# Second-layernorm prologue moved two slots earlier onto its own buffer, with the weight-quantisation steps reordered in the slots and in the first FFN block

A Trainium2 kernel in raw Bass, reviewed for correctness before it was run.

## The reference

~~~python
import numpy as np
import jax
import jax.numpy as jnp
def _softmax(x, axis=-1):
    return jax.nn.softmax(x, axis=axis)
def _gelu(x):
    return jax.nn.gelu(x, approximate=True)
def _silu(x):
    return jax.nn.silu(x)
def _sigmoid(x):
    return jax.nn.sigmoid(x)
def _layernorm(x, axis=-1, eps=1e-05):
    m = jnp.mean(x, axis=axis, keepdims=True)
    v = jnp.var(x, axis=axis, keepdims=True)
    return (x - m) / jnp.sqrt(v + eps)
def _scatter_add(tgt, idx, src, axis=0):
    return tgt.at[idx].add(src)
def _segment_sum(src, seg, n):
    return jax.ops.segment_sum(src, seg, n)
kernel_name = 'mk_xattn_ffn_d1_seqx_r4_6b01bd'
def setup_inputs(seed: int=0):
    np.random.seed(seed)
    _w = jnp.asarray
    def _rec_inputs():
        import jax
        import jax.numpy as jnp
        _rk = jax.random.key(seed)
        x = -0.0005207 + 1.001 * jax.random.normal(jax.random.fold_in(_rk, 1), (16, 128, 512), jnp.float32)
        _lenS = 128 - jax.random.randint(jax.random.fold_in(_rk, 7), (16,), 0, max(1, 128 // 4) + 1, jnp.int32)
        _lenS2 = 128 - jax.random.randint(jax.random.fold_in(_rk, 8), (16,), 0, max(1, 128 // 4) + 1, jnp.int32)
        _ctx_2048P = jax.random.normal(jax.random.fold_in(_rk, 11), (16, 16, 512), jnp.float32)
        _ctx_2048c = jax.random.dirichlet(jax.random.fold_in(_rk, 511), 0.3 * jnp.ones((16,), jnp.float32), (16, 128))
        _ctx_2048t = jnp.einsum('bsk,bkd->bsd', _ctx_2048c, _ctx_2048P)
        _ctx_2048t = _ctx_2048t * jax.lax.rsqrt(jnp.mean(jnp.square(_ctx_2048t)) + 1e-12) * 0.953939
        ctx_2048 = -0.000514642 + 1.00011 * (_ctx_2048t + 0.3 * jax.random.normal(jax.random.fold_in(_rk, 611), (16, 128, 512), jnp.float32))
        return (x, ctx_2048)
    x, ctx_2048 = _rec_inputs()
    def _L0_xattn_setup():
        import jax, jax.numpy as jnp
        import numpy as np
        from math import sqrt
        key = jax.random.key(seed)
        kq, kk, kv = jax.random.split(key, 3)
        B, D, N = (8, 128, 512)
        Q = jax.random.normal(kq, (B, D, N), dtype=jnp.float32)
        K = jax.random.normal(kk, (B, D, N), dtype=jnp.float32)
        V = jax.random.normal(kv, (B, D, N), dtype=jnp.float32)
        return {'Q': Q, 'K': K, 'V': V}
    _L0_xattn_all = _L0_xattn_setup()
    _L0_xattn_in = {k: v for k, v in _L0_xattn_all.items() if k in ()}
    del _L0_xattn_all
    def _L0_ffn_setup():
        import jax, jax.numpy as jnp
        import numpy as np
        GROUP_SIZE = 64
        def ternary_quant(w_fp32, g=GROUP_SIZE):
            w = w_fp32.astype(jnp.bfloat16)
            w_g = w.reshape(-1, g)
            scale = jnp.clip(jnp.mean(jnp.abs(w_g), axis=-1, keepdims=True), 1e-08, None)
            q = jnp.clip(jnp.round(w_g / scale), -1, 1)
            w_hat = (q * scale).reshape(w.shape)
            return w + jax.lax.stop_gradient(w_hat - w)
        def rms_norm(x):
            eps = jnp.finfo(x.dtype).eps.astype(jnp.float32)
            xf = x.astype(jnp.float32)
            inv = jax.lax.rsqrt(jnp.mean(xf * xf, axis=-1, keepdims=True) + eps)
            return (xf * inv).astype(x.dtype)
        key = jax.random.key(seed)
        k1, k2, k3 = jax.random.split(key, 3)
        B, S, D = (2, 512, 512)
        H = 4 * D
        x = jax.random.normal(k1, (B, S, D), dtype=jnp.float32).astype(jnp.bfloat16)
        w_gate_up = jax.random.normal(k2, (2 * H, D), dtype=jnp.float32) * 0.02
        w_proj = jax.random.normal(k3, (D, H), dtype=jnp.float32) * 0.02
        return {'x': x, 'w_gate_up': w_gate_up, 'w_proj': w_proj}
    _L0_ffn_all = _L0_ffn_setup()
    _L0_ffn_in = {k: v for k, v in _L0_ffn_all.items() if k in ('w_gate_up', 'w_proj')}
    del _L0_ffn_all
    return {'x': x, 'ctx_2048': ctx_2048, 'L0_ffn_w_gate_up': _L0_ffn_in['w_gate_up'], 'L0_ffn_w_proj': _L0_ffn_in['w_proj']}
def reference(x, ctx_2048, L0_ffn_w_gate_up, L0_ffn_w_proj):
    import jax
    import jax.numpy as jnp
    def _L0_xattn_ref(Q, K, V):
        import jax, jax.numpy as jnp
        import numpy as np
        from math import sqrt
        dk = Q.shape[1]
        x = jnp.einsum('bdn,bdm->bnm', Q, K) / sqrt(dk)
        score = jax.nn.sigmoid(x)
        out = jnp.einsum('bvn,bnm->bvm', V, score)
        return out
    def _L0_ffn_ref(x, w_gate_up, w_proj):
        import jax, jax.numpy as jnp
        import numpy as np
        GROUP_SIZE = 64
        def ternary_quant(w_fp32, g=GROUP_SIZE):
            w = w_fp32.astype(jnp.bfloat16)
            w_g = w.reshape(-1, g)
            scale = jnp.clip(jnp.mean(jnp.abs(w_g), axis=-1, keepdims=True), 1e-08, None)
            q = jnp.clip(jnp.round(w_g / scale), -1, 1)
            w_hat = (q * scale).reshape(w.shape)
            return w + jax.lax.stop_gradient(w_hat - w)
        def rms_norm(x):
            eps = jnp.finfo(x.dtype).eps.astype(jnp.float32)
            xf = x.astype(jnp.float32)
            inv = jax.lax.rsqrt(jnp.mean(xf * xf, axis=-1, keepdims=True) + eps)
            return (xf * inv).astype(x.dtype)
        wq_gu = ternary_quant(w_gate_up)
        gu = jnp.einsum('bsd,hd->bsh', x, wq_gu)
        gate, up = jnp.split(gu, 2, axis=-1)
        h = jax.nn.silu(gate) * up
        hn = rms_norm(h)
        wq_p = ternary_quant(w_proj)
        return jnp.einsum('bsh,dh->bsd', hn, wq_p)
    x = x + _L0_xattn_ref(_layernorm(x, axis=-1), ctx_2048, ctx_2048)
    x = x + _L0_ffn_ref(_layernorm(x, axis=-1), L0_ffn_w_gate_up, L0_ffn_w_proj)
    return x
_drawn_inputs = setup_inputs
def setup_inputs(seed=0):
    import zlib
    import numpy as np
    out = dict(_drawn_inputs(seed))
    spreads = {}
    factors = {}
    for name, (base, spread) in spreads.items():
        noise = np.random.default_rng([zlib.crc32(name.encode()), seed]).standard_normal(out[name].shape)
        drawn = base * np.exp(spread * noise) if base else spread * noise
        out[name] = jnp.asarray(drawn.astype(out[name].dtype))
    for name, factor in factors.items():
        out[name] = (out[name] * factor).astype(out[name].dtype)
    return out
~~~

## The kernel before

This version passed the check below.

~~~python
from contextlib import ExitStack
import concourse.bass as bass
from concourse import mybir
F32 = mybir.dt.float32
F32R = mybir.dt.float32r
F16 = mybir.dt.float16
BF16 = mybir.dt.bfloat16
U32 = mybir.dt.uint32
ALU = mybir.AluOpType
ACT = mybir.ActivationFunctionType
AX = mybir.AxisListType
P = 128
GROUP = 64
X_SCALE = 2048.0
BF16_1E8 = 1.0011717677116394e-08
LN_EPS = 1e-5
RMS_EPS = 2.0 ** -23
def wait(engine, semaphore, value):
    if isinstance(value, int) and value <= 0:
        return
    engine.wait_ge(semaphore, value)
def alone(engine, semaphore, value, made, count):
    engine.wait_ge(made, count)
    wait(engine, semaphore, value)
def row(tensor, i):
    if isinstance(i, int):
        return tensor[:, i, :]
    return tensor[:, bass.ds(i, 1), :].rearrange("p a n -> p (a n)")
def xattn_ffn(nc, x, ctx, w_gate_up, w_proj, out):
    B, S, D = x.shape
    H = w_proj.shape[1]
    KD = D // P
    HC = H // P
    TILES = B
    TPB = 4
    BLOCKS = TILES // TPB
    TOK = TPB * P
    W_COLS = 2 * D
    GPS = W_COLS // GROUP
    GU_STEPS = 2 * H // P // 2
    PER_J = 4
    NJ = HC // PER_J
    LAST = B - 1
    LN2_AT = B - TPB
    assert S == P and D == 512 and H == 4 * D and GU_STEPS == B
    with ExitStack() as stack:
        def sb(name, shape, dt, at=stack):
            return at.enter_context(nc.sbuf_tensor(name, shape, dt))
        def psum(name, shape, dt):
            return stack.enter_context(nc.psum_tensor(name, shape, dt))
        def sem(name):
            return stack.enter_context(nc.semaphore(name))
        X1 = sb("X1", [P, TILES, D], F32)
        WT = sb("WT", [P, 2 * H // P, D], BF16)
        x2T = sb("x2T", [P, 2 * TPB, 2 * D], F16)
        normed = [sb(f"normed{i}", [P, D], F32) for i in range(2)]
        x2_parts = sb("x2_parts", [P, 2, D], F16)
        w_in = [sb(f"w_in{i}", [P, W_COLS], BF16) for i in range(2)]
        w_abs = sb("w_abs", [P, W_COLS], BF16)
        w_q = sb("w_q", [P, W_COLS], BF16)
        scale_b = sb("scale_b", [P, W_COLS], BF16)
        half_b = sb("half_b", [P, W_COLS], BF16)
        w_sum = sb("w_sum", [P, GPS], F32)
        w_scale = sb("w_scale", [P, GPS], BF16)
        ident = sb("ident", [P, P], F32)
        ident16 = sb("ident16", [P, P], F16)
        identb = sb("identb", [P, P], BF16)
        ones = sb("ones", [P, 1], F32)
        neg_half = sb("neg_half", [P, TPB], F32)
        stats = sb("stats", [P, 6], F32)
        mean_var = [sb(f"mean_var{i}", [P, 2], F32) for i in range(2)]
        var_eps = [sb(f"var_eps{i}", [P, 1], F32) for i in range(2)]
        rstd = [sb(f"rstd{i}", [P, 1], F32) for i in range(2)]
        stats2 = sb("stats2", [P, 6], F32)
        mean_var2 = sb("mean_var2", [P, 2], F32)
        var_eps2 = sb("var_eps2", [P, 1], F32)
        rstd2 = sb("rstd2", [P, 1], F32)
        mean_sq = sb("mean_sq", [P, TPB], F32)
        inv_rms = sb("inv_rms", [P, TPB], F32)
        with ExitStack() as phase1:
            C = [sb(f"C{i}", [P, D], F32, phase1) for i in range(2)]
            scores = [sb(f"scores{i}", [P, KD, D], F32, phase1) for i in range(2)]
            VT = [sb(f"VT{i}", [P, D], F32, phase1) for i in range(2)]
            q_hi = [sb(f"q_hi{i}", [P, D], F32R, phase1) for i in range(2)]
            q_lo = [sb(f"q_lo{i}", [P, D], F32R, phase1) for i in range(2)]
            k_hi = [sb(f"k_hi{i}", [P, D], F32R, phase1) for i in range(2)]
            k_lo = [sb(f"k_lo{i}", [P, D], F32R, phase1) for i in range(2)]
        with ExitStack() as phase2:
            h_hi = sb("h_hi", [P, HC, TOK], F32R, phase2)
            h_lo = sb("h_lo", [P, HC, TOK], F32R, phase2)
            WpT = sb("WpT", [P, HC, D], F32R, phase2)
            silu = [sb(f"silu{i}", [P, TOK], F32, phase2) for i in range(2)]
            h = [sb(f"h{i}", [P, TOK], F32, phase2) for i in range(2)]
            h_sq = sb("h_sq", [P, TOK], F32, phase2)
            sq_acc = sb("sq_acc", [P, TOK], F32, phase2)
        pair = [psum(f"pair{i}", [P, 2, D], F32) for i in range(2)]
        acc = [psum(f"acc{i}", [P, D], F32) for i in range(2)]
        w_bank = psum("w_bank", [P, 2 * D], BF16)
        x_bank = psum("x_bank", [P, 2 * D], F16)
        attn_out, vt_bank = acc
        ss_bank = w_bank[:, 0:2 * TPB].bitcast(F32)
        x_in = [sem(f"x_in{i}") for i in range(2)]
        ctx_in = [sem(f"ctx_in{i}") for i in range(2)]
        wt_in = [sem(f"wt_in{i}") for i in range(2)]
        out_done = sem("out_done")
        ident_made, consts_made, idents_cast = sem("ident_made"), sem("consts_made"), sem("idents_cast")
        s_stats, var_ready, rstd_ready, q_ready = sem("s_stats"), sem("var_ready"), sem("rstd_ready"), sem("q_ready")
        kh_ready, qh_ready, kl_ready, ql_ready = sem("kh_ready"), sem("qh_ready"), sem("kl_ready"), sem("ql_ready")
        vt_done, vt_ready = sem("vt_done"), sem("vt_ready")
        qk_done, sig_ready, av_done, res_ready = sem("qk_done"), sem("sig_ready"), sem("av_done"), sem("res_ready")
        wsum_ready, wscale_ready, wabs_ready, wb_ready, w_step, w_quant = (
            sem("wsum_ready"), sem("wscale_ready"), sem("wabs_ready"), sem("wb_ready"), sem("w_step"), sem("w_quant"))
        wt_done, wt_ready = sem("wt_done"), sem("wt_ready")
        s_stats2, var2_ready, rstd2_ready, x2_ready = sem("s_stats2"), sem("var2_ready"), sem("rstd2_ready"), sem("x2_ready")
        x2h_ready, x2l_ready, xt_done, xt_ready = sem("x2h_ready"), sem("x2l_ready"), sem("xt_done"), sem("xt_ready")
        gate_done, up_done, silu_ready, h_ready = sem("gate_done"), sem("up_done"), sem("silu_ready"), sem("h_ready")
        hh_ready, hl_ready, sq_ready, acc_ready = sem("hh_ready"), sem("hl_ready"), sem("sq_ready"), sem("acc_ready")
        ss_done, ms_ready, inv_ready = sem("ss_done"), sem("ms_ready"), sem("inv_ready")
        proj_done, out_ready = sem("proj_done"), sem("out_ready")
        FREE = 2
        def batch(dram, b):
            if isinstance(b, int):
                return dram[b]
            return dram[bass.ds(b, 1)].rearrange("a s d -> (a s) d")
        wg_rows = w_gate_up.rearrange("(n t p) d -> n p t d", t=2, p=P)
        wp_rows = w_proj.rearrange("(j p) (f c) -> f j p c", p=P, c=W_COLS)
        WP_STEPS = wp_rows.shape[0] * wp_rows.shape[1]
        STEPS = GU_STEPS + WP_STEPS
        block = stack.enter_context(nc.Block())
        @block.sync
        def _(sp):
            def load(b, p):
                if not isinstance(b, int) or b >= 2:
                    sp.wait_ge(var_ready, b - 1)
                sp.dma_start(row(X1, b), batch(x, b)).then_inc(x_in[p], 16)
                if not isinstance(b, int) or b >= 2:
                    sp.wait_ge(kl_ready, b - 1)
                    sp.wait_ge(vt_done, b - 1)
                sp.dma_start(C[p][:, :], batch(ctx, b)).then_inc(ctx_in[p], 16)
            load(0, 0)
            load(1, 1)
            with sp.Fori(1, B // 2) as i:
                for p in range(2):
                    load(i * 2 + p, p)
            with sp.Fori(0, TILES) as t:
                sp.wait_ge(out_ready, t + 1)
                sp.dma_start(batch(out, t), row(X1, t)).then_inc(out_done, 16)
            sp.wait_ge(out_done, 16 * TILES)
        @block.gpsimd
        def _(pool):
            def load_w(n, p):
                wait(pool, w_quant, n - 1)
                src = wg_rows[n] if isinstance(n, int) else wg_rows[bass.ds(n, 1)].rearrange("a p t d -> (a p) t d")
                pool.dma_start(w_in[p][:, :].rearrange("p (t d) -> p t d", t=2), src).then_inc(wt_in[p], 16)
            def load_wp(j, f):
                wait(pool, w_quant, j * 2 + (GU_STEPS + f - 1))
                src = wp_rows[f, j] if isinstance(j, int) else wp_rows[f, bass.ds(j, 1)].rearrange("a p c -> (a p) c")
                pool.dma_start(w_in[f][:, :], src).then_inc(wt_in[f], 16)
            def rstd_of(b, p):
                pool.wait_ge(var_ready, b + 1)
                nc.gpsimd.tensor_tensor(rstd[p][:, :], var_eps[p][:, :], neg_half[:, 0:1], ALU.pow).then_inc(rstd_ready, 1)
            def low_parts(b, p):
                wait(pool, qk_done, 2 * (b - 1))
                pool.wait_ge(kh_ready, b + 1)
                nc.gpsimd.tensor_tensor(k_lo[p][:, :], C[p][:, :], k_hi[p][:, :].bitcast(F32),
                                        ALU.subtract).then_inc(kl_ready, 1)
                pool.wait_ge(qh_ready, b + 1)
                nc.gpsimd.tensor_tensor(q_lo[p][:, :], normed[p][:, :], q_hi[p][:, :].bitcast(F32),
                                        ALU.subtract).then_inc(ql_ready, 1)
            def rstd2_of(t):
                pool.wait_ge(var2_ready, t + 1)
                nc.gpsimd.tensor_tensor(rstd2[:, :], var_eps2[:, :], neg_half[:, 0:1], ALU.pow).then_inc(rstd2_ready, 1)
            def x2_low(t, p):
                pool.wait_ge(x2h_ready, t + 1)
                nc.gpsimd.tensor_tensor(x2_parts[:, 1, :], normed[p][:, :], x2_parts[:, 0, :],
                                        ALU.subtract).then_inc(x2l_ready, 1)
            load_w(0, 0)
            load_w(1, 1)
            nc.gpsimd.memset(ident[:, :], 0.0).then_inc(ident_made, 1)
            pool.wait_ge(ident_made, 1)
            nc.gpsimd.affine_select(out=ident[:, :], in_=ident[:, :], compare_op=ALU.not_equal, fill=1.0, base=0,
                                    pattern=[[-1, P]], channel_multiplier=1).then_inc(ident_made, 1)
            pool.wait_ge(consts_made, 2)
            rstd_of(0, 0)
            low_parts(0, 0)
            rstd_of(1, 1)
            def slot(b, p):
                if not isinstance(b, int) or b + 1 <= LAST:
                    low_parts(b + 1, 1 - p)
                if not isinstance(b, int) or b + 2 <= LAST:
                    rstd_of(b + 2, p)
                if isinstance(b, int) and b >= LN2_AT:
                    rstd2_of(b - LN2_AT)
                    x2_low(b - LN2_AT, p)
                if not isinstance(b, int) or b + 2 < GU_STEPS:
                    load_w(b + 2, p)
                else:
                    load_wp(0, p)
            slot(0, 0)
            slot(1, 1)
            with pool.Fori(1, LN2_AT // 2) as i:
                slot(i * 2, 0)
                slot(i * 2 + 1, 1)
            for b in range(LN2_AT, B):
                slot(b, b % 2)
            load_wp(1, 0)
            def ffn_block(b):
                first = isinstance(b, int) and b == 0
                last = isinstance(b, int) and b == BLOCKS - 1
                alone(pool, ss_done, b, consts_made, 2)
                nc.gpsimd.memset(sq_acc[:, :], 0.0).then_inc(acc_ready, 1)
                def chunks(j, odd=False, even=False):
                    for cc in range(PER_J):
                        g = b * HC + j * PER_J + cc
                        if first:
                            pool.wait_ge(hh_ready, g + 1)
                            nc.gpsimd.tensor_tensor(row(h_lo, j * PER_J + cc), h[cc % 2][:, :],
                                                    row(h_hi, j * PER_J + cc).bitcast(F32),
                                                    ALU.subtract).then_inc(hl_ready, 1)
                        pool.wait_ge(sq_ready, g + 1)
                        pool.wait_ge(acc_ready, g + b + 1)
                        nc.gpsimd.tensor_tensor(sq_acc[:, :], sq_acc[:, :], h_sq[:, :], ALU.add).then_inc(acc_ready, 1)
                        if cc == 0 and not last:
                            rstd2_of((b + 1) * TPB + j)
                        if cc == 1 and not last:
                            x2_low((b + 1) * TPB + j, 0)
                        if cc == 2 and odd:
                            load_wp(j + 1, 1)
                        if cc == 3 and even:
                            load_wp(j + 2, 0)
                if first:
                    with pool.Fori(0, NJ - 2) as j:
                        chunks(j, True, True)
                    chunks(NJ - 2, True)
                    chunks(NJ - 1)
                else:
                    with pool.Fori(0, NJ) as j:
                        chunks(j)
                pool.wait_ge(ms_ready, b + 1)
                nc.gpsimd.tensor_tensor(inv_rms[:, :], mean_sq[:, :], neg_half[:, :], ALU.pow).then_inc(inv_ready, 1)
            ffn_block(0)
            with pool.Fori(1, BLOCKS - 1) as b:
                ffn_block(b)
            ffn_block(BLOCKS - 1)
        @block.scalar
        def _(act):
            def kq_high(b, p, landed):
                wait(act, qk_done, 2 * (b - 1))
                act.wait_ge(ctx_in[p], landed)
                nc.scalar.activation(k_hi[p][:, :], C[p][:, :], ACT.Copy).then_inc(kh_ready, 1)
                act.wait_ge(q_ready, b + 1)
                nc.scalar.activation(q_hi[p][:, :], normed[p][:, :], ACT.Copy).then_inc(qh_ready, 1)
            def spread_scales(n):
                act.wait_ge(wscale_ready, n + 1)
                wait(act, w_step, n * 4 - 2)
                s = w_scale[:, :].unsqueeze(2).broadcast_to([P, GPS, GROUP])
                nc.scalar.activation(half_b[:, :].rearrange("p (g e) -> p g e", e=GROUP), s, ACT.Copy,
                                     scale=0.5).then_inc(wb_ready, 1)
                nc.scalar.activation(scale_b[:, :].rearrange("p (g e) -> p g e", e=GROUP), s,
                                     ACT.Copy).then_inc(wb_ready, 1)
            def wt_out(n):
                act.wait_ge(wt_done, n + 1)
                dst = WT[:, bass.ds(n * 2, 2), :] if not isinstance(n, int) else WT[:, 2 * n:2 * n + 2, :]
                nc.scalar.activation(dst.rearrange("p a n -> p (a n)"), w_bank[:, :], ACT.Copy).then_inc(wt_ready, 1)
            def x2_high(t, p):
                act.wait_ge(x2_ready, t + 1)
                wait(act, xt_done, t)
                nc.scalar.activation(x2_parts[:, 0, :], normed[p][:, :], ACT.Copy).then_inc(x2h_ready, 1)
            def xt_out(t, at):
                act.wait_ge(xt_done, t + 1)
                nc.scalar.activation(row(x2T, at), x_bank[:, :], ACT.Copy).then_inc(xt_ready, 1)
            kq_high(0, 0, 16)
            spread_scales(0)
            def slot(b, p, half):
                if not isinstance(b, int) or b + 1 <= LAST:
                    kq_high(b + 1, 1 - p, 16 * (half + 1 + p))
                act.wait_ge(vt_done, b + 1)
                wait(act, av_done, b - 1)
                nc.scalar.activation(VT[p][:, :], vt_bank[:, :], ACT.Copy).then_inc(vt_ready, 1)
                for i in range(2):
                    act.wait_ge(qk_done, b * 2 + i + 1)
                    nc.scalar.activation(scores[p][:, 2 * i:2 * i + 2, :], pair[i][:, :, :], ACT.Sigmoid,
                                         scale=float(S) ** -0.5).then_inc(sig_ready, 1)
                spread_scales(b + 1)
                if not isinstance(b, int) or b >= 1:
                    wt_out(b - 1)
                if isinstance(b, int) and b > LN2_AT:
                    xt_out(b - LN2_AT - 1, b - LN2_AT - 1)
                if isinstance(b, int) and b >= LN2_AT:
                    x2_high(b - LN2_AT, p)
            slot(0, 0, 0)
            slot(1, 1, 0)
            with act.Fori(1, LN2_AT // 2) as i:
                slot(i * 2, 0, i)
                slot(i * 2 + 1, 1, i)
            for b in range(LN2_AT, B):
                slot(b, b % 2, b // 2)
            spread_scales(GU_STEPS + 1)
            wt_out(LAST)
            xt_out(TPB - 1, TPB - 1)
            def ffn_block(b, at_next):
                first = isinstance(b, int) and b == 0
                last = isinstance(b, int) and b == BLOCKS - 1
                def chunks(j, more=False):
                    for cc in range(PER_J):
                        g = b * HC + j * PER_J + cc
                        p = cc % 2
                        act.wait_ge(gate_done, g + 1)
                        nc.scalar.activation(silu[p][:, :], pair[p][:, 0, :], ACT.Silu,
                                             scale=1.0 / X_SCALE).then_inc(silu_ready, 1)
                        if first and cc in (1, 3):
                            wp_out(j, cc // 2)
                        act.wait_ge(h_ready, g + 1 + FREE)
                        act.wait_ge(acc_ready, g + b + 1)
                        nc.scalar.activation(h_sq[:, :], h[p][:, :], ACT.Square).then_inc(sq_ready, 1)
                        if more and cc in (1, 3):
                            spread_scales(j * 2 + (GU_STEPS + 2 + cc // 2))
                        if cc == 1 and not last:
                            x2_high((b + 1) * TPB + j, 0)
                        if cc == 3 and not last:
                            xt_out((b + 1) * TPB + j, at_next * TPB + j)
                if first:
                    with act.Fori(0, NJ - 1) as j:
                        chunks(j, True)
                    chunks(NJ - 1)
                else:
                    with act.Fori(0, NJ) as j:
                        chunks(j)
            def wp_out(j, f):
                act.wait_ge(wt_done, j * 2 + (GU_STEPS + f + 1))
                dst = WpT[:, 8 * f:8 * f + 8, bass.ds(j * P, P)]
                nc.scalar.activation(dst, w_bank[:, :].rearrange("p (c d) -> p c d", d=P), ACT.Copy).then_inc(wt_ready, 1)
            ffn_block(0, 1)
            with act.Fori(1, BLOCKS - 1) as b:
                ffn_block(b, b - 1)
            ffn_block(BLOCKS - 1, 0)
        @block.vector
        def _(dve):
            def ln1_stats(b, p, landed):
                dve.wait_ge(x_in[p], landed)
                nc.vector.bn_stats(stats[:, :], row(X1, b)).then_inc(s_stats, 1)
                dve.wait_ge(s_stats, b * 2 + 1)
            def ln1_variance(b, p):
                nc.vector.bn_aggr(mean_var[p][:, :], stats[:, :]).then_inc(s_stats, 1)
                dve.wait_ge(s_stats, b * 2 + 2)
                nc.vector.tensor_scalar(var_eps[p][:, :], mean_var[p][:, 1:2], LN_EPS, None,
                                        ALU.add).then_inc(var_ready, 1)
            def ln1_apply(b, p):
                dve.wait_ge(rstd_ready, b + 1)
                wait(dve, ql_ready, b - 1)
                nc.vector.tensor_scalar(normed[p][:, :], row(X1, b), mean_var[p][:, 0:1], rstd[p][:, :],
                                        ALU.subtract, ALU.mult).then_inc(q_ready, 1)
            def residual(b):
                dve.wait_ge(av_done, b + 1)
                nc.vector.tensor_tensor(row(X1, b), row(X1, b), attn_out[:, :], ALU.add).then_inc(res_ready, 1)
            def group_scales(n, p, landed):
                dve.wait_ge(wt_in[p], landed)
                nc.vector.tensor_reduce(w_sum[:, :], w_in[p][:, :].rearrange("p (g e) -> p g e", e=GROUP), AX.X, ALU.add,
                                        apply_absolute_value=True).then_inc(wsum_ready, 1)
            def round_scales(n):
                dve.wait_ge(wsum_ready, n + 1)
                wait(dve, wb_ready, n * 2)
                nc.vector.tensor_scalar(w_scale[:, :], w_sum[:, :], 1.0 / GROUP, BF16_1E8, ALU.mult,
                                        ALU.max).then_inc(wscale_ready, 1)
            def magnitudes(n, p):
                wait(dve, w_quant, n)
                nc.vector.tensor_scalar(w_abs[:, :].bitcast(U32), w_in[p][:, :].bitcast(U32), 0x7FFF7FFF, None,
                                        ALU.bitwise_and).then_inc(wabs_ready, 1)
            def q_mask(n):
                wait(dve, wt_done, n)
                dve.wait_ge(wb_ready, n * 2 + 1)
                dve.wait_ge(wabs_ready, n + 1)
                nc.vector.tensor_tensor(w_q[:, :], w_abs[:, :], half_b[:, :], ALU.is_gt).then_inc(w_step, 1)
            def q_hat(n):
                dve.wait_ge(wb_ready, n * 2 + 2)
                dve.wait_ge(w_step, n * 4 + 1)
                nc.vector.tensor_tensor(w_q[:, :], w_q[:, :], scale_b[:, :], ALU.mult).then_inc(w_step, 1)
            def q_minus(n):
                dve.wait_ge(w_step, n * 4 + 2)
                nc.vector.tensor_tensor(w_q[:, :], w_q[:, :], w_abs[:, :], ALU.subtract).then_inc(w_step, 1)
            def q_plus(n):
                dve.wait_ge(w_step, n * 4 + 3)
                nc.vector.tensor_tensor(w_q[:, :], w_q[:, :], w_abs[:, :], ALU.add).then_inc(w_step, 1)
            def q_sign(n, p):
                dve.wait_ge(w_step, n * 4 + 4)
                nc.vector.scalar_tensor_tensor(w_q[:, :].bitcast(U32), w_in[p][:, :].bitcast(U32), 0x80008000,
                                               w_q[:, :].bitcast(U32), ALU.bitwise_and,
                                               ALU.bitwise_or).then_inc(w_quant, 1)
            def ln2_stats(t):
                wait(dve, rstd2_ready, t)
                nc.vector.bn_stats(stats2[:, :], row(X1, t)).then_inc(s_stats2, 1)
                dve.wait_ge(s_stats2, t * 2 + 1)
            def ln2_variance(t):
                nc.vector.bn_aggr(mean_var2[:, :], stats2[:, :]).then_inc(s_stats2, 1)
                dve.wait_ge(s_stats2, t * 2 + 2)
                nc.vector.tensor_scalar(var_eps2[:, :], mean_var2[:, 1:2], X_SCALE ** -2, LN_EPS * X_SCALE ** -2,
                                        ALU.mult, ALU.add).then_inc(var2_ready, 1)
            def ln2_apply(t, p):
                dve.wait_ge(rstd2_ready, t + 1)
                wait(dve, x2l_ready, t)
                nc.vector.tensor_scalar(normed[p][:, :], row(X1, t), mean_var2[:, 0:1], rstd2[:, :],
                                        ALU.subtract, ALU.mult).then_inc(x2_ready, 1)
            nc.vector.memset(ones[:, :], 1.0).then_inc(consts_made, 1)
            nc.vector.memset(neg_half[:, :], -0.5).then_inc(consts_made, 1)
            ln1_stats(0, 0, 16)
            ln1_variance(0, 0)
            dve.wait_ge(ident_made, 2)
            nc.vector.tensor_copy(ident16[:, :], ident[:, :]).then_inc(idents_cast, 1)
            nc.vector.tensor_copy(identb[:, :], ident[:, :]).then_inc(idents_cast, 1)
            ln1_apply(0, 0)
            ln1_stats(1, 1, 16)
            ln1_variance(1, 1)
            group_scales(0, 0, 16)
            round_scales(0)
            magnitudes(0, 0)
            def slot(b, p, half):
                if isinstance(b, int) and b > LN2_AT:
                    dve.wait_ge(x2l_ready, b - LN2_AT)
                if not isinstance(b, int) or b + 1 <= LAST:
                    ln1_apply(b + 1, 1 - p)
                if not isinstance(b, int) or b >= 2:
                    residual(b - 2)
                q_mask(b)
                group_scales(b + 1, 1 - p, 16 * (half + 1 + p))
                q_hat(b)
                round_scales(b + 1)
                ahead = not isinstance(b, int) or b + 2 <= LAST
                if ahead:
                    ln1_stats(b + 2, p, 16 * (half + 2))
                q_minus(b)
                if ahead:
                    ln1_variance(b + 2, p)
                if isinstance(b, int) and b >= LN2_AT:
                    ln2_stats(b - LN2_AT)
                q_plus(b)
                if isinstance(b, int) and b >= LN2_AT:
                    ln2_variance(b - LN2_AT)
                q_sign(b, p)
                magnitudes(b + 1, 1 - p)
                if isinstance(b, int) and b >= LN2_AT:
                    dve.wait_ge(ql_ready, b + 1)
                    ln2_apply(b - LN2_AT, p)
            slot(0, 0, 0)
            slot(1, 1, 0)
            with dve.Fori(1, LN2_AT // 2) as i:
                slot(i * 2, 0, i)
                slot(i * 2 + 1, 1, i)
            for b in range(LN2_AT, B):
                slot(b, b % 2, b // 2)
            residual(LAST - 1)
            n = GU_STEPS
            q_mask(n)
            group_scales(n + 1, 1, 16 * ((n + 1) // 2 + 1))
            q_hat(n)
            round_scales(n + 1)
            q_minus(n)
            q_plus(n)
            q_sign(n, 0)
            magnitudes(n + 1, 1)
            residual(LAST)
            dve.wait_ge(sig_ready, 2 * B)
            dve.sem_inc(h_ready, FREE)
            dve.sem_inc(hl_ready, FREE)
            def ffn_block(b):
                first = isinstance(b, int) and b == 0
                last = isinstance(b, int) and b == BLOCKS - 1
                def chunks(j, odd=False, even=False):
                    for cc in range(PER_J):
                        c = j * PER_J + cc
                        g = b * HC + j * PER_J + cc
                        p = cc % 2
                        n = j * 2 + (GU_STEPS + 1 + cc // 2)
                        step = (odd, odd, even, even)[cc]
                        more = step and (cc < 2 and even or cc >= 2)
                        f = 1 - cc // 2
                        if cc == 0 and not last:
                            ln2_stats((b + 1) * TPB + j)
                        dve.wait_ge(silu_ready, g + 1)
                        dve.wait_ge(up_done, g + 1)
                        dve.wait_ge(hl_ready, g + 1)
                        nc.vector.tensor_tensor(h[p][:, :], silu[p][:, :], pair[p][:, 1, :], ALU.mult).then_inc(h_ready, 1)
                        if step and p == 0:
                            q_mask(n)
                        if step and p == 1:
                            q_minus(n)
                        if cc == 0 and not last:
                            ln2_variance((b + 1) * TPB + j)
                        dve.wait_ge(h_ready, g + 1 + FREE)
                        nc.vector.tensor_copy(row(h_hi, c), h[p][:, :]).then_inc(hh_ready, 1)
                        if cc == 1 and not last:
                            ln2_apply((b + 1) * TPB + j, 0)
                        if not first:
                            dve.wait_ge(hh_ready, g + 1)
                            nc.vector.tensor_tensor(row(h_lo, c), h[p][:, :], row(h_hi, c).bitcast(F32),
                                                    ALU.subtract).then_inc(hl_ready, 1)
                        if step and p == 0:
                            q_hat(n)
                            if more:
                                group_scales(n + 1, 1 - f, j * 16 + 16 * ((GU_STEPS + 2 + cc // 2) // 2 + 1))
                                round_scales(n + 1)
                        if step and p == 1:
                            q_plus(n)
                            q_sign(n, f)
                            if more:
                                magnitudes(n + 1, 1 - f)
                if first:
                    with dve.Fori(0, NJ - 1) as j:
                        chunks(j, True, True)
                    chunks(NJ - 1, True)
                else:
                    with dve.Fori(0, NJ) as j:
                        chunks(j)
                dve.wait_ge(ss_done, b + 1)
                nc.vector.tensor_scalar(mean_sq[:, :], ss_bank, 1.0 / H, RMS_EPS * X_SCALE ** 2,
                                        ALU.mult, ALU.add).then_inc(ms_ready, 1)
                dve.wait_ge(inv_ready, b + 1)
                for u in range(TPB):
                    t = b * TPB + u
                    dve.wait_ge(proj_done, t + 1)
                    nc.vector.scalar_tensor_tensor(row(X1, t), acc[u % 2][:, :], inv_rms[:, u:u + 1], row(X1, t),
                                                   ALU.mult, ALU.add).then_inc(out_ready, 1)
            ffn_block(0)
            with dve.Fori(1, BLOCKS - 1) as b:
                ffn_block(b)
            ffn_block(BLOCKS - 1)
        @block.tensor
        def _(pe):
            def transpose_ctx(b, p, landed):
                pe.wait_ge(ctx_in[p], landed)
                wait(pe, vt_ready, b)
                for n in range(KD):
                    last = nc.tensor.transpose(vt_bank[:, n * P:(n + 1) * P], C[p][:, n * P:(n + 1) * P], ident[:, :])
                last.then_inc(vt_done, 1)
            def qk(b, p):
                pe.wait_ge(kl_ready, b + 1)
                pe.wait_ge(ql_ready, b + 1)
                for i in range(2):
                    wait(pe, sig_ready, b * 2 + i - 1)
                    for r in range(2):
                        n = slice((2 * i + r) * P, (2 * i + r + 1) * P)
                        for a, (left, right) in enumerate(((q_hi, k_hi), (q_hi, k_lo), (q_lo, k_hi))):
                            last = nc.tensor.matmul(pair[i][:, r, :], left[p][:, n], right[p][:, :],
                                                    start=(a == 0), stop=(a == 2))
                    last.then_inc(qk_done, 1)
            def transpose_w(n):
                pe.wait_ge(w_quant, n + 1)
                wait(pe, wt_ready, n)
                for k in range(W_COLS // P):
                    last = nc.tensor.transpose(w_bank[:, k * P:(k + 1) * P], w_q[:, k * P:(k + 1) * P], identb[:, :])
                last.then_inc(wt_done, 1)
            def attend(b, p):
                pe.wait_ge(sig_ready, b * 2 + 2)
                pe.wait_ge(vt_ready, b + 1)
                wait(pe, res_ready, b)
                for n in range(KD):
                    last = nc.tensor.matmul(attn_out[:, :], VT[p][:, n * P:(n + 1) * P], scores[p][:, n, :],
                                            start=(n == 0), stop=(n == KD - 1))
                last.then_inc(av_done, 1)
            def transpose_x2(t):
                pe.wait_ge(x2l_ready, t + 1)
                wait(pe, xt_ready, t)
                for part in range(2):
                    for k in range(KD):
                        at = (part * KD + k) * P
                        last = nc.tensor.transpose(x_bank[:, at:at + P], x2_parts[:, part, k * P:(k + 1) * P],
                                                   ident16[:, :])
                last.then_inc(xt_done, 1)
            def slot(b, p, half):
                transpose_ctx(b, p, 16 * (half + 1))
                qk(b, p)
                if not isinstance(b, int) or b >= 1:
                    transpose_w(b - 1)
                    if isinstance(b, int) and b > LN2_AT:
                        transpose_x2(b - LN2_AT - 1)
                    attend(b - 1, 1 - p)
            pe.wait_ge(ident_made, 2)
            pe.wait_ge(idents_cast, 2)
            slot(0, 0, 0)
            slot(1, 1, 0)
            with pe.Fori(1, LN2_AT // 2) as i:
                slot(i * 2, 0, i)
                slot(i * 2 + 1, 1, i)
            for b in range(LN2_AT, B):
                slot(b, b % 2, b // 2)
            transpose_w(LAST)
            transpose_x2(TPB - 1)
            attend(LAST, 1)
            def ffn_block(b, at):
                first = isinstance(b, int) and b == 0
                last_block = isinstance(b, int) and b == BLOCKS - 1
                with pe.Fori(0, NJ) as j:
                    pe.wait_ge(xt_ready, b * TPB + TPB)
                    for cc in range(PER_J):
                        g = b * HC + j * PER_J + cc
                        p = cc % 2
                        pe.wait_ge(h_ready, g + (FREE - 1))
                        for side, done in ((0, gate_done), (1, up_done)):
                            w = row(WT, j * PER_J + (side * HC + cc))
                            for k in range(KD):
                                for part in range(2):
                                    n = (part * KD + k) * P
                                    rows = (x2T[:, at * TPB:(at + 1) * TPB, n:n + P] if isinstance(at, int)
                                            else x2T[:, bass.ds(at * TPB, TPB), n:n + P])
                                    last = nc.tensor.matmul(pair[p][:, side, :], w[:, k * P:(k + 1) * P], rows,
                                                            start=(k == 0 and part == 0),
                                                            stop=(k == KD - 1 and part == 1))
                            last.then_inc(done, 1)
                        if first and cc in (0, 2):
                            transpose_w(j * 2 + (GU_STEPS + cc // 2))
                        if cc == 2 and not last_block:
                            transpose_x2((b + 1) * TPB + j)
                if first:
                    pe.wait_ge(wt_ready, STEPS)
                for u in range(TPB):
                    wait(pe, out_ready, b * TPB + (u - 1))
                    for c in range(HC):
                        if u == 0:
                            pe.wait_ge(hl_ready, b * HC + (c + 1 + FREE))
                        for part, rows in enumerate((h_hi, h_lo)):
                            last = nc.tensor.matmul(acc[u % 2][:, :], rows[:, c, u * P:(u + 1) * P], WpT[:, c, :],
                                                    start=(c == 0 and part == 0), stop=(c == HC - 1 and part == 1))
                    last.then_inc(proj_done, 1)
                    if u == 0:
                        pe.wait_ge(acc_ready, b * (HC + 1) + (HC + 1))
                        wait(pe, ms_ready, b)
                        for v in range(TPB):
                            ss = nc.tensor.matmul(ss_bank[:, v:v + 1], sq_acc[:, v * P:(v + 1) * P], ones[:, :],
                                                  start=True, stop=True)
                        ss.then_inc(ss_done, 1)
            pe.wait_ge(wt_ready, GU_STEPS)
            ffn_block(0, 0)
            with pe.Fori(1, BLOCKS - 1) as b:
                ffn_block(b, b * -1 + 2)
            ffn_block(BLOCKS - 1, 1)
def kernel(x, ctx_2048, L0_ffn_w_gate_up, L0_ffn_w_proj):
    import numpy as np
    import concourse.bacc as bacc
    from concourse.bass_utils import run_bass_kernel_spmd
    nc = bacc.Bacc("TRN2", target_bir_lowering=False, num_devices=1)
    arrays, args = {}, []
    for name, a in (("x", x), ("ctx", ctx_2048), ("w_gate_up", L0_ffn_w_gate_up), ("w_proj", L0_ffn_w_proj)):
        arrays[name] = np.ascontiguousarray(a)
        args.append(nc.dram_tensor(name, arrays[name].shape, mybir.dt.from_np(arrays[name].dtype),
                                   kind="ExternalInput").ap())
    args.append(nc.dram_tensor("out", arrays["x"].shape, F32, kind="ExternalOutput").ap())
    xattn_ffn(nc, *args)
    return run_bass_kernel_spmd(nc, [arrays], core_ids=[0]).results[0]["out"]
~~~

## The change

The four second-layernorm tiles that feed FFN block 0 now run in slots 10 to 13 instead of 12 to 15, so their transposes finish before the phase change rather than on its critical path. They use a new phase-1 buffer, `x2_early`, instead of sharing `normed`, which allows the two extra waits that guarded `normed` to be dropped. The vector work is reordered so that layernorm statistics are issued earlier and the group reduction fills the gap before `q_sign`. In FFN block 0 the three middle quantisation steps run together, `q_sign` is issued sooner, and the next `w_proj` load starts one chunk earlier.

~~~diff
--- before.py
+++ after.py
@@ -40,9 +40,9 @@
     GU_STEPS = 2 * H // P // 2
     PER_J = 4
     NJ = HC // PER_J
     LAST = B - 1
-    LN2_AT = B - TPB
+    LN2_AT = B - TPB - 2
     assert S == P and D == 512 and H == 4 * D and GU_STEPS == B
     with ExitStack() as stack:
         def sb(name, shape, dt, at=stack):
             return at.enter_context(nc.sbuf_tensor(name, shape, dt))
@@ -84,8 +84,9 @@
             q_hi = [sb(f"q_hi{i}", [P, D], F32R, phase1) for i in range(2)]
             q_lo = [sb(f"q_lo{i}", [P, D], F32R, phase1) for i in range(2)]
             k_hi = [sb(f"k_hi{i}", [P, D], F32R, phase1) for i in range(2)]
             k_lo = [sb(f"k_lo{i}", [P, D], F32R, phase1) for i in range(2)]
+            x2_early = sb("x2_early", [P, D], F32, phase1)
         with ExitStack() as phase2:
             h_hi = sb("h_hi", [P, HC, TOK], F32R, phase2)
             h_lo = sb("h_lo", [P, HC, TOK], F32R, phase2)
             WpT = sb("WpT", [P, HC, D], F32R, phase2)
@@ -117,8 +118,10 @@
         hh_ready, hl_ready, sq_ready, acc_ready = sem("hh_ready"), sem("hl_ready"), sem("sq_ready"), sem("acc_ready")
         ss_done, ms_ready, inv_ready = sem("ss_done"), sem("ms_ready"), sem("inv_ready")
         proj_done, out_ready = sem("proj_done"), sem("out_ready")
         FREE = 2
+        def ln2_slot(b):
+            return isinstance(b, int) and LN2_AT <= b < LN2_AT + TPB
         def batch(dram, b):
             if isinstance(b, int):
                 return dram[b]
             return dram[bass.ds(b, 1)].rearrange("a s d -> (a s) d")
@@ -169,11 +172,11 @@
                                         ALU.subtract).then_inc(ql_ready, 1)
             def rstd2_of(t):
                 pool.wait_ge(var2_ready, t + 1)
                 nc.gpsimd.tensor_tensor(rstd2[:, :], var_eps2[:, :], neg_half[:, 0:1], ALU.pow).then_inc(rstd2_ready, 1)
-            def x2_low(t, p):
+            def x2_low(t, rows):
                 pool.wait_ge(x2h_ready, t + 1)
-                nc.gpsimd.tensor_tensor(x2_parts[:, 1, :], normed[p][:, :], x2_parts[:, 0, :],
+                nc.gpsimd.tensor_tensor(x2_parts[:, 1, :], rows[:, :], x2_parts[:, 0, :],
                                         ALU.subtract).then_inc(x2l_ready, 1)
             load_w(0, 0)
             load_w(1, 1)
             nc.gpsimd.memset(ident[:, :], 0.0).then_inc(ident_made, 1)
@@ -188,15 +191,16 @@
                 if not isinstance(b, int) or b + 1 <= LAST:
                     low_parts(b + 1, 1 - p)
                 if not isinstance(b, int) or b + 2 <= LAST:
                     rstd_of(b + 2, p)
-                if isinstance(b, int) and b >= LN2_AT:
+                if ln2_slot(b):
                     rstd2_of(b - LN2_AT)
-                    x2_low(b - LN2_AT, p)
                 if not isinstance(b, int) or b + 2 < GU_STEPS:
                     load_w(b + 2, p)
                 else:
                     load_wp(0, p)
+                if ln2_slot(b):
+                    x2_low(b - LN2_AT, x2_early)
             slot(0, 0)
             slot(1, 1)
             with pool.Fori(1, LN2_AT // 2) as i:
                 slot(i * 2, 0)
@@ -221,12 +225,12 @@
                         pool.wait_ge(acc_ready, g + b + 1)
                         nc.gpsimd.tensor_tensor(sq_acc[:, :], sq_acc[:, :], h_sq[:, :], ALU.add).then_inc(acc_ready, 1)
                         if cc == 0 and not last:
                             rstd2_of((b + 1) * TPB + j)
+                        if cc == 1 and odd:
+                            load_wp(j + 1, 1)
                         if cc == 1 and not last:
-                            x2_low((b + 1) * TPB + j, 0)
-                        if cc == 2 and odd:
-                            load_wp(j + 1, 1)
+                            x2_low((b + 1) * TPB + j, normed[0])
                         if cc == 3 and even:
                             load_wp(j + 2, 0)
                 if first:
                     with pool.Fori(0, NJ - 2) as j:
@@ -261,12 +265,12 @@
             def wt_out(n):
                 act.wait_ge(wt_done, n + 1)
                 dst = WT[:, bass.ds(n * 2, 2), :] if not isinstance(n, int) else WT[:, 2 * n:2 * n + 2, :]
                 nc.scalar.activation(dst.rearrange("p a n -> p (a n)"), w_bank[:, :], ACT.Copy).then_inc(wt_ready, 1)
-            def x2_high(t, p):
+            def x2_high(t, rows):
                 act.wait_ge(x2_ready, t + 1)
                 wait(act, xt_done, t)
-                nc.scalar.activation(x2_parts[:, 0, :], normed[p][:, :], ACT.Copy).then_inc(x2h_ready, 1)
+                nc.scalar.activation(x2_parts[:, 0, :], rows[:, :], ACT.Copy).then_inc(x2h_ready, 1)
             def xt_out(t, at):
                 act.wait_ge(xt_done, t + 1)
                 nc.scalar.activation(row(x2T, at), x_bank[:, :], ACT.Copy).then_inc(xt_ready, 1)
             kq_high(0, 0, 16)
@@ -283,22 +287,21 @@
                                          scale=float(S) ** -0.5).then_inc(sig_ready, 1)
                 spread_scales(b + 1)
                 if not isinstance(b, int) or b >= 1:
                     wt_out(b - 1)
-                if isinstance(b, int) and b > LN2_AT:
-                    xt_out(b - LN2_AT - 1, b - LN2_AT - 1)
-                if isinstance(b, int) and b >= LN2_AT:
-                    x2_high(b - LN2_AT, p)
+                if isinstance(b, int) and ln2_slot(b - 1):
+                    xt_out(b - 1 - LN2_AT, b - 1 - LN2_AT)
+                if ln2_slot(b):
+                    x2_high(b - LN2_AT, x2_early)
             slot(0, 0, 0)
             slot(1, 1, 0)
             with act.Fori(1, LN2_AT // 2) as i:
                 slot(i * 2, 0, i)
                 slot(i * 2 + 1, 1, i)
             for b in range(LN2_AT, B):
                 slot(b, b % 2, b // 2)
+            wt_out(LAST)
             spread_scales(GU_STEPS + 1)
-            wt_out(LAST)
-            xt_out(TPB - 1, TPB - 1)
             def ffn_block(b, at_next):
                 first = isinstance(b, int) and b == 0
                 last = isinstance(b, int) and b == BLOCKS - 1
                 def chunks(j, more=False):
@@ -315,9 +318,9 @@
                         nc.scalar.activation(h_sq[:, :], h[p][:, :], ACT.Square).then_inc(sq_ready, 1)
                         if more and cc in (1, 3):
                             spread_scales(j * 2 + (GU_STEPS + 2 + cc // 2))
                         if cc == 1 and not last:
-                            x2_high((b + 1) * TPB + j, 0)
+                            x2_high((b + 1) * TPB + j, normed[0])
                         if cc == 3 and not last:
                             xt_out((b + 1) * TPB + j, at_next * TPB + j)
                 if first:
                     with act.Fori(0, NJ - 1) as j:
@@ -394,12 +397,12 @@
                 nc.vector.bn_aggr(mean_var2[:, :], stats2[:, :]).then_inc(s_stats2, 1)
                 dve.wait_ge(s_stats2, t * 2 + 2)
                 nc.vector.tensor_scalar(var_eps2[:, :], mean_var2[:, 1:2], X_SCALE ** -2, LN_EPS * X_SCALE ** -2,
                                         ALU.mult, ALU.add).then_inc(var2_ready, 1)
-            def ln2_apply(t, p):
+            def ln2_apply(t, rows):
                 dve.wait_ge(rstd2_ready, t + 1)
                 wait(dve, x2l_ready, t)
-                nc.vector.tensor_scalar(normed[p][:, :], row(X1, t), mean_var2[:, 0:1], rstd2[:, :],
+                nc.vector.tensor_scalar(rows[:, :], row(X1, t), mean_var2[:, 0:1], rstd2[:, :],
                                         ALU.subtract, ALU.mult).then_inc(x2_ready, 1)
             nc.vector.memset(ones[:, :], 1.0).then_inc(consts_made, 1)
             nc.vector.memset(neg_half[:, :], -0.5).then_inc(consts_made, 1)
             ln1_stats(0, 0, 16)
@@ -413,34 +416,31 @@
             group_scales(0, 0, 16)
             round_scales(0)
             magnitudes(0, 0)
             def slot(b, p, half):
-                if isinstance(b, int) and b > LN2_AT:
-                    dve.wait_ge(x2l_ready, b - LN2_AT)
                 if not isinstance(b, int) or b + 1 <= LAST:
                     ln1_apply(b + 1, 1 - p)
                 if not isinstance(b, int) or b >= 2:
                     residual(b - 2)
                 q_mask(b)
-                group_scales(b + 1, 1 - p, 16 * (half + 1 + p))
-                q_hat(b)
-                round_scales(b + 1)
                 ahead = not isinstance(b, int) or b + 2 <= LAST
                 if ahead:
                     ln1_stats(b + 2, p, 16 * (half + 2))
-                q_minus(b)
+                q_hat(b)
                 if ahead:
                     ln1_variance(b + 2, p)
-                if isinstance(b, int) and b >= LN2_AT:
+                if ln2_slot(b):
                     ln2_stats(b - LN2_AT)
+                q_minus(b)
+                if ln2_slot(b):
+                    ln2_variance(b - LN2_AT)
                 q_plus(b)
-                if isinstance(b, int) and b >= LN2_AT:
-                    ln2_variance(b - LN2_AT)
+                group_scales(b + 1, 1 - p, 16 * (half + 1 + p))
                 q_sign(b, p)
+                round_scales(b + 1)
                 magnitudes(b + 1, 1 - p)
-                if isinstance(b, int) and b >= LN2_AT:
-                    dve.wait_ge(ql_ready, b + 1)
-                    ln2_apply(b - LN2_AT, p)
+                if ln2_slot(b):
+                    ln2_apply(b - LN2_AT, x2_early)
             slot(0, 0, 0)
             slot(1, 1, 0)
             with dve.Fori(1, LN2_AT // 2) as i:
                 slot(i * 2, 0, i)
@@ -449,14 +449,14 @@
                 slot(b, b % 2, b // 2)
             residual(LAST - 1)
             n = GU_STEPS
             q_mask(n)
-            group_scales(n + 1, 1, 16 * ((n + 1) // 2 + 1))
             q_hat(n)
-            round_scales(n + 1)
             q_minus(n)
             q_plus(n)
+            group_scales(n + 1, 1, 16 * ((n + 1) // 2 + 1))
             q_sign(n, 0)
+            round_scales(n + 1)
             magnitudes(n + 1, 1)
             residual(LAST)
             dve.wait_ge(sig_ready, 2 * B)
             dve.sem_inc(h_ready, FREE)
@@ -481,29 +481,27 @@
                         nc.vector.tensor_tensor(h[p][:, :], silu[p][:, :], pair[p][:, 1, :], ALU.mult).then_inc(h_ready, 1)
                         if step and p == 0:
                             q_mask(n)
                         if step and p == 1:
-                            q_minus(n)
+                            q_sign(n, f)
                         if cc == 0 and not last:
                             ln2_variance((b + 1) * TPB + j)
                         dve.wait_ge(h_ready, g + 1 + FREE)
                         nc.vector.tensor_copy(row(h_hi, c), h[p][:, :]).then_inc(hh_ready, 1)
                         if cc == 1 and not last:
-                            ln2_apply((b + 1) * TPB + j, 0)
+                            ln2_apply((b + 1) * TPB + j, normed[0])
                         if not first:
                             dve.wait_ge(hh_ready, g + 1)
                             nc.vector.tensor_tensor(row(h_lo, c), h[p][:, :], row(h_hi, c).bitcast(F32),
                                                     ALU.subtract).then_inc(hl_ready, 1)
                         if step and p == 0:
                             q_hat(n)
-                            if more:
-                                group_scales(n + 1, 1 - f, j * 16 + 16 * ((GU_STEPS + 2 + cc // 2) // 2 + 1))
-                                round_scales(n + 1)
-                        if step and p == 1:
+                            q_minus(n)
                             q_plus(n)
-                            q_sign(n, f)
-                            if more:
-                                magnitudes(n + 1, 1 - f)
+                        if step and p == 1 and more:
+                            group_scales(n + 1, 1 - f, j * 16 + 16 * ((GU_STEPS + 2 + cc // 2) // 2 + 1))
+                            magnitudes(n + 1, 1 - f)
+                            round_scales(n + 1)
                 if first:
                     with dve.Fori(0, NJ - 1) as j:
                         chunks(j, True, True)
                     chunks(NJ - 1, True)
@@ -569,11 +567,11 @@
                 transpose_ctx(b, p, 16 * (half + 1))
                 qk(b, p)
                 if not isinstance(b, int) or b >= 1:
                     transpose_w(b - 1)
-                    if isinstance(b, int) and b > LN2_AT:
-                        transpose_x2(b - LN2_AT - 1)
                     attend(b - 1, 1 - p)
+                    if ln2_slot(b):
+                        transpose_x2(b - LN2_AT)
             pe.wait_ge(ident_made, 2)
             pe.wait_ge(idents_cast, 2)
             slot(0, 0, 0)
             slot(1, 1, 0)
@@ -582,9 +580,8 @@
                 slot(i * 2 + 1, 1, i)
             for b in range(LN2_AT, B):
                 slot(b, b % 2, b // 2)
             transpose_w(LAST)
-            transpose_x2(TPB - 1)
             attend(LAST, 1)
             def ffn_block(b, at):
                 first = isinstance(b, int) and b == 0
                 last_block = isinstance(b, int) and b == BLOCKS - 1
~~~

## The check

The check is the build for the chip, then a run in the instruction-level simulator with its race detector on. The run must end, and the outputs must be finite and agree with the reference within bounds. The ways it can end:

A. it passes
B. a data race: two accesses to the same memory (SBUF, PSUM or DRAM) that nothing orders, a PSUM bank conflict among them
C. a semaphore race: a wait that different increments can meet, or an increment or clear that is not ordered with a wait and can change what the wait sees
D. deadlock or hang: instructions wait on each other for ever, whether the build finds the cycle, the simulator stops, or the run times out
E. NaN or inf turns up in an output or on the way
F. wrong values: finite, but they differ from the reference by more than the check allows
G. a read of memory that was never written or still holds another tile's data, or an access out of bounds
H. the build refuses the kernel: no space, an operand or instruction that the hardware rules do not allow, or a check of the builder such as low-precision accumulation
I. the chip stops the program with an error

## The review, before the run

With B=16 and TPB=4, `LN2_AT` is 10. The register loops cover slots 2..9 through `Fori(1, 5)`, and slots 10..15 are unrolled. `ln2_slot` holds for 10..13.

**Removed waits (least trust).** The old slot start waited on `x2l_ready`, which also proved that `ln2_apply(t-1)` had finished with `mean_var2`. Program order should not be trusted here: the Trainium skill's VectorE page says the DRAIN does not make a same-engine read-after-write safe.
- A chain still exists. PE slot b-1 ends with `transpose_x2(t-1)`, which waits `x2l_ready >= t`.
- PE slot b then runs `transpose_w(b-1)`, and DVE's `q_mask(b)` waits `wt_done >= b`. `ln2_variance(t)` comes after that `q_mask`.
- `rstd2` is safe because Pool passed `x2_low(t-1)` before `rstd2_of(t)`.
- The dropped `ql_ready` wait guarded only `normed[p]`, which phase-1 LN2 no longer writes.

**`x2_early`.** DVE writes it after `wait(dve, x2l_ready, t)`. Act reads it after `x2_ready`, and Pool reads it after `x2h_ready`.
- With stack allocation it sits at phase-1 bytes 40960..43008, which is `h_lo` row 4 in phase 2.
- Its last reader is `x2_low(3)`. That leads to `xt_done`, `xt_ready >= 4`, the FFN gate matmuls, `h`, `hh_ready`, and only then Pool's `h_lo` write.
- Phase 1 totals 43008 bytes per partition against 110592 for phase 2, so peak space does not grow.

**LN2 counts.** PE transposes in slots 10..13 and Act's `xt_out` runs in slots 11..14, giving four each. Block 0 waits `xt_ready` 4. The removed tail calls match. `x2_parts` and `x_bank` keep their `xt_done` and `xt_ready` guards.

**Cycles in a slot.** PE slot b now ends by waiting for DVE, Act and Pool of the same slot.
- DVE needs PE only up to `transpose_w(b-1)`, which precedes the new wait.
- Act's `spread_scales(b+1)` waits for `round_scales(b+1)`, now late in DVE slot b. Nothing DVE does before it needs Act beyond `kq_high(b+1)`.
- Pool's `load_w(b+2)` waits `w_quant >= b+1`, and `q_sign(b)` needs nothing from `x2_low`.
- `xt_out(t-1)` needs PE slot b-1 only. No cycle was found.

**LN1 order.** `ln1_variance(b+2)` overwrites `mean_var[p]` after `q_mask(b)`, whose `wt_done` implies `qk(b)` and `ql_ready >= b+1`, hence `ln1_apply(b)`. For b=0, `rstd_ready >= 2` follows Pool's `low_parts(0, 0)`, which needs `q_ready` 1.

**Quantisation buffers.** `w_sum` is rewritten after `q_mask(b)` saw `wb_ready`, so `round_scales(b)` is done. `w_scale` is guarded by `wb_ready >= 2n`. `half_b` and `scale_b` are guarded by `w_step >= 4n-2`, and `w_abs` by `w_quant`.

**FFN block 0.**
- `q_sign(2j+17)` precedes the cc=1 `h_hi` copy. Pool's `load_wp(j+1, 1)` waits `w_quant >= 2j+18` after consuming `hh_ready`.
- `group_scales` at cc=1 waits 160+16j on `w_in[0]`. The loads are eight `load_w`, then `load_wp(0..j+1, 0)`, which is 10+j. At cc=3 the same count holds for `w_in[1]`.
- Act's cc=1 `spread_scales(2j+18)` waits for the end of DVE cc=1. That code does not need Act's following `x2_high`.
- The last trip does step 23 with no successor, so `w_quant` ends at 24 and `wt_ready` at 24, equal to `STEPS`.

**Tail.** `wt_out(LAST)` needs `transpose_w(15)`, which needs `w_quant` 16. `spread_scales(17)` needs `w_step` 66, reached by `q_hat(16)`. `group_scales(17)` waits 144, the ninth load of `w_in[1]`.

**Phase change.** `h_hi` covers C, scores, VT, `q_hi` and `q_lo`. DVE has passed `residual(LAST)`, hence `av_done` 16. The `sq_acc` memset lies beyond phase 1.

**PSUM.** Eight banks as before. The Trainium skill's PSUM page treats any two engines on one bank and quadrant as a collision, and every bank handoff here still has its semaphore.

**Numerics and dtypes.** Each element sees the same operations in the same order. `x2_early` is F32, as `normed` is. No read comes before a write.

Chances: A 90%, B 4%, C 1%, D 2%, E 0.5%, F 1%, G 0.5%, H 0.8%, I 0.2%.
Forecast: A

## The result

The version passed the check.

## An earlier try

An earlier version of this change deadlocked:

~~~text
DeadlockException: Deadlock detected!
simulate(): machine quiescent with 6 timeline(s) still parked — deadlock:
  core 0 I-1447: parked on SemWait { wait: SyncWait { sync_type: semaphore, id: 142, ant_name: Some("silu_ready"), wait_mode: sem_ge_reg, wait_value: None, wait_reg: Some("DVE_tmp_1443") }, receive_overhead_ns: 11 }
  core 0 I-3849: parked on SemWait { wait: SyncWait { sync_type: semaphore, id: 152, ant_name: Some("out_ready"), wait_mode: sem_ge_reg, wait_value: None, wait_reg: Some("SP_tmp_104") }, receive_overhead_ns: 0 }
  core 0 I-3854: parked on SemWait { wait: SyncWait { sync_type: semaphore, id: 144, ant_name: Some("hh_ready"), wait_mode: sem_ge_reg, wait_value: None, wait_reg: Some("Pool_tmp_257") }, receive_overhead_ns: 8 }
  core 0 I-3939: parked on SemWait { wait: SyncWait { sync_type: semaphore, id: 139, ant_name: Some("xt_ready"), wait_mode: sem_ge_imm, wait_value: Some(4), wait_reg: None }, receive_overhead_ns: 12 }
  core 0 I-753: parked on SemWait { wait: SyncWait { sync_type: semaphore, id: 140, ant_name: Some("gate_done"), wait_mode: sem_ge_reg, wait_value: None, wait_reg: Some("Activation_tmp_750") }, receive_overhead_ns: 8 }
[cut]
~~~

From that version to this one:

~~~diff
--- before.py
+++ after.py
@@ -41,7 +41,7 @@
     PER_J = 4
     NJ = HC // PER_J
     LAST = B - 1
-    LN2_AT = B - TPB
+    LN2_AT = B - TPB - 2
     assert S == P and D == 512 and H == 4 * D and GU_STEPS == B
     with ExitStack() as stack:
         def sb(name, shape, dt, at=stack):
~~~

## Why

**The LN2 count, settled by the earlier try.** The earlier version differs from this one only in `LN2_AT = B - TPB`, which is 12. There `ln2_slot` holds for slots 12 to 15, so PE runs four `transpose_x2` calls. Act drains `x_bank` one slot later, under `if isinstance(b, int) and ln2_slot(b - 1):`. The loop ends at slot 15, so only slots 13, 14 and 15 qualify. The tail call `xt_out(TPB - 1, TPB - 1)` had been removed, so `xt_ready` stops at 3.

PE then stands in `ffn_block(0)` at `pe.wait_ge(xt_ready, b * TPB + TPB)`. That is the printed wait on `xt_ready` with `wait_value: Some(4)`. An immediate 4 fits only this line, since `transpose_x2` waits for at most 3 in the slots and takes a register value in the FFN. Act has left its slots and is parked on `gate_done`. Its next `xt_out` is at `cc == 3` of a chunk, behind that wait. PE's gate matmuls come after PE's own wait, so neither moves. DVE on `silu_ready`, Pool on `hh_ready` and SP on `out_ready` wait downstream. The sixth parked timeline is cut from the print.

With `LN2_AT` at 10, PE transposes in slots 10 to 13 and Act drains in slots 11 to 14. Both make four, before the FFN begins. An odd value would break something else. At 11, `Fori(1, LN2_AT // 2)` covers slots 2 to 9 and `range(LN2_AT, B)` starts at 11, so slot 10 disappears (not run).

**`mean_var2` without the old wait.** The removed `dve.wait_ge(x2l_ready, b - LN2_AT)` also proved that `ln2_apply(t-1)` had read `mean_var2`. A longer chain replaces it. PE's slot b-1 ends with `transpose_x2(t-1)`, which waits for `x2l_ready` at t. Then PE's slot b runs `transpose_w(b - 1)`, and `q_mask(b)` waits for `wt_done` at b. `ln2_variance(t)` comes after that mask. Moving `ln2_variance` above `q_mask` would take it out of this chain (not run).

**`x2_early`.** DVE's rewrite sits behind `wait(dve, x2l_ready, t)`. Pool raises that semaphore after its own read, which itself waited for Act's `x2h_ready`, so one wait covers both readers. Phase 2 reuses the bytes for part of `h_lo`. Pool's last read there precedes `xt_ready` at 4, the gate matmuls, and the `hh_ready` that Pool waits on before it writes `h_lo`.

**Earlier LN1 variance.** `ln1_variance(b + 2, p)` overwrites `mean_var[p]` sooner than before. It still follows `q_mask(b)`. From b=1 on, the `wt_done` it saw came after `qk(b)`, which waited for `pe.wait_ge(ql_ready, b + 1)`, and that needs `ln1_apply(b)`. At b=0 there is no `wt_done` wait; there `ln1_apply(1, 1)` waits for `rstd_ready` at 2, which Pool raises after `low_parts(0, 0)` has waited for `qh_ready`, and that needs `ln1_apply(0, 0)`.

**Quantisation order.** `group_scales(b + 1)` rewrites `w_sum` after `q_mask(b)` has seen `wb_ready`, so `round_scales(b)` is over. In FFN block 0, `load_wp(j + 1, 1)` waits for `w_quant` at 2j+18. `q_sign(2j+17)` raises it at `cc == 1`, before the `h_hi` copy whose `hh_ready` Pool has already consumed. The two later `group_scales` waits are both 160+16j, and each buffer has had 10+j loads by then.

**Not settled.** No run omits any one of these waits, so the orderings other than the `xt_ready` count rest on the code and on one clean pass of the race detector. Nothing shown gives a running time.

## On a chip

No chip run is shown, so the simulator's pass leaves execution on trn2 open. The Trainium skill's VectorE page says the DRAIN does not make a same-engine read-after-write safe. The code's same-engine reads of fresh results on DVE therefore depend on its semaphore waits and on the chains through other engines. That statement does not cover a write after a read, such as the reuse of `mean_var2`, which the code also orders by such a chain.

## The review in hindsight

The forecast of A was right. The deciding step was the count: "PE transposes in slots 10..13 and Act's `xt_out` runs in slots 11..14, giving four each." This was checked against the `xt_ready` wait of 4 and the removed tail calls. It is exactly the sum that fails with `LN2_AT` at 12, where Act gets only three drains.

The review also rebuilt the replacement for the dropped `x2l_ready` wait through PE and `q_mask`, rather than trusting program order on DVE.

One sentence gives a wider bound than needed: "Nothing DVE does before it needs Act beyond `kq_high(b+1)`." Up to `round_scales(b+1)`, DVE needs nothing from Act's slot b. Its direct wait on Act there is for `wb_ready`, from `spread_scales(b)` in Act's slot b-1, or before the slots when b is 0. The conclusion that there is no cycle is unaffected.

## What to carry to other kernels

When a pipeline stage moves to other slots and its tail calls are deleted, count every producer and consumer over the real range, especially a consumer that runs one slot behind: the earlier try lost one drain this way and deadlocked. When a wait is removed, list every buffer it protected, not only the one that moved, and find the chain of waits that now covers each. Do not count program order alone as ordering two conflicting accesses on DVE; find the waits between them.
